# A change to a kernel

A Trainium2 kernel in Tile for eight cores. Each change is traced through the code before it is run; then its result is given, and at the end why.

## The inputs

From the reference program:

~~~python
kernel_name = 'mk_seq_postln_d1_jaxref_r4_5dc73c'
_drawn_inputs = setup_float32
def setup_float32(seed: int=0):
    np.random.seed(seed)
    _w = jnp.asarray
    def _L0_attn_setup():
        import jax, jax.numpy as jnp
        import numpy as np
        B, L, D = (8, 1024, 256)
        key = jax.random.key(0)
        k1, k2, k3, k4, k5 = jax.random.split(key, 5)
        s = 1.0 / np.sqrt(D)
        return {'x': jax.random.normal(k1, (B, L, D), dtype=jnp.float32), 'Wg': jax.random.uniform(k2, (1, D), dtype=jnp.float32, minval=-s, maxval=s), 'bg': jax.random.uniform(k3, (1,), dtype=jnp.float32, minval=-s, maxval=s), 'Wout': jax.random.uniform(k4, (D, D), dtype=jnp.float32, minval=-s, maxval=s), 'bout': jax.random.uniform(k5, (D,), dtype=jnp.float32, minval=-s, maxval=s)}
    _L0_attn_in = _L0_attn_setup()
    def _L0_ffn_setup():
        import jax, jax.numpy as jnp
        import numpy as np
        DIM = 256
        def _reference_tuple_inner(x, W_r, W_k, W_v, mu_r, mu_k):
            B, T, C = x.shape
            x_prev = jnp.concatenate([jnp.zeros((B, 1, C), x.dtype), x[:, :-1, :]], axis=1)
            xr = mu_r * x + (1.0 - mu_r) * x_prev
            xk = mu_k * x + (1.0 - mu_k) * x_prev
            r = jax.nn.sigmoid(jnp.einsum('btc,dc->btd', xr, W_r))
            k = jnp.einsum('btc,dc->btd', xk, W_k)
            k_act = jnp.square(jax.nn.relu(k))
            out = r * jnp.einsum('btc,dc->btd', k_act, W_v)
            new_state = x[:, -1, :]
            return (out, new_state)
        key = jax.random.key(0)
        ks = jax.random.split(key, 6)
        B, T, C = (8, 512, DIM)
        x = jax.random.normal(ks[0], (B, T, C), dtype=jnp.float32)
        s = 1.0 / np.sqrt(C)
        W_r = jax.random.uniform(ks[1], (C, C), jnp.float32, -s, s)
        W_k = jax.random.uniform(ks[2], (C, C), jnp.float32, -s, s)
        W_v = jax.random.uniform(ks[3], (C, C), jnp.float32, -s, s)
        mu_r = jax.random.uniform(ks[4], (C,), jnp.float32)
        mu_k = jax.random.uniform(ks[5], (C,), jnp.float32)
        return {'x': x, 'W_r': W_r, 'W_k': W_k, 'W_v': W_v, 'mu_r': mu_r, 'mu_k': mu_k}
    _L0_ffn_in = _L0_ffn_setup()
    _d = {'L0_attn_x': _L0_attn_in['x'], 'L0_attn_Wg': _L0_attn_in['Wg'], 'L0_attn_bg': _L0_attn_in['bg'], 'L0_attn_Wout': _L0_attn_in['Wout'], 'L0_attn_bout': _L0_attn_in['bout'], 'L0_ffn_W_r': _L0_ffn_in['W_r'], 'L0_ffn_W_k': _L0_ffn_in['W_k'], 'L0_ffn_W_v': _L0_ffn_in['W_v'], 'L0_ffn_mu_r': _L0_ffn_in['mu_r'], 'L0_ffn_mu_k': _L0_ffn_in['mu_k']}
    _x0 = _d['L0_attn_x']
    _d['L0_attn_x'] = jax.random.normal(jax.random.fold_in(jax.random.key(0), 1), (2, 2048, 256), dtype=_x0.dtype)
    del _x0
    return _d
def setup_float32(seed=0):
    import zlib
    import numpy as np
    out = dict(_drawn_inputs(seed))
    spreads = {}
    factors = {'L0_ffn_W_r': 3.084, 'L0_ffn_mu_r': 6.452}
    for name, (base, spread) in spreads.items():
        noise = np.random.default_rng([zlib.crc32(name.encode()), seed]).standard_normal(out[name].shape)
        drawn = base * np.exp(spread * noise) if base else spread * noise
        out[name] = jnp.asarray(drawn.astype(out[name].dtype))
    for name, factor in factors.items():
        out[name] = (out[name] * factor).astype(out[name].dtype)
    return out
def setup_inputs():
    return {k: jnp.asarray(v).astype(jnp.bfloat16) for k, v in setup_float32(0).items()}
~~~

## The kernel

This version passes the check below.

~~~python
from contextlib import ExitStack
from concourse import bass, mybir
from concourse.libnrt import (
    PhysicalAddress,
    get_dma_mask_from_physical,
    logical_to_physical_core_id,
)
from concourse.masks import make_identity
BF = mybir.dt.bfloat16
F32 = mybir.dt.float32
ACT = mybir.ActivationFunctionType
OP = mybir.AluOpType
POOL = mybir.EngineType.Pool
SP = mybir.EngineType.SP
NODE = 128
P = 128
T = 512
C = 256
NT = 4
EPS = 1e-5
N_WARM = 4
def input_shard_spec():
    return {"L0_attn_x": ("core_a", ("core_b", "hbm"), None)}
def _phys(node_id_4):
    return [logical_to_physical_core_id(lg, node_id_4, trn_type="TRN2") for lg in range(NODE)]
def _mask(src, dst, taken, n):
    free = get_dma_mask_from_physical(src, dst) & ~taken
    es = [e for e in range(16) if free >> e & 1][:n]
    assert len(es) == n
    return sum(1 << e for e in es)
def kernel(tc, ins, outs):
    nc = tc.nc
    x = ins["L0_attn_x"]
    out = outs[0]
    n_arms = NODE if _phys(0) == _phys(1) else 4 * NODE
    H = T // 2
    with ExitStack() as es:
        cst = es.enter_context(tc.sbuf_pool(name="cst", bufs=1))
        sb = es.enter_context(tc.sbuf_pool(name="sb", bufs=1))
        wk = es.enter_context(tc.sbuf_pool(name="wk", bufs=8))
        ps = es.enter_context(tc.psum_pool(name="ps", bufs=1))
        es.enter_context(
            tc.manual_schedule(
                engines={
                    mybir.EngineType.PE,
                    mybir.EngineType.Activation,
                    mybir.EngineType.DVE,
                    mybir.EngineType.Pool,
                }
            )
        )
        def bank(shape, dt, name, at):
            return ps.tile(shape, dt, name=name, tag=at)
        rcvE = sb.tile([7, C], BF, name="rcvE")
        rcvP = sb.tile([6, 2], F32, name="rcvP")
        rcvX = sb.tile([1, C], BF, name="rcvX")
        dumE = sb.tile([1, 6, C], BF, name="dumE")
        dumP = sb.tile([6, 2], F32, name="dumP")
        dumX = sb.tile([1, C], BF, name="dumX")
        gat = [sb.tile([P, 8, C], BF, name=f"gat{j}") for j in range(NT)]
        o = [sb.tile([P, C], BF, name=f"o{j}") for j in range(NT)]
        xn = sb.tile([P, NT, C], BF, name="xn")
        xv = x[0].rearrange("(j p) c -> p j c", p=P)
        for i in range(2):
            nc.sync.dma_start(out=xn[:, 2 * i : 2 * i + 2, :], in_=xv[:, 2 * i : 2 * i + 2, :])
        wg = cst.tile([P, 2], BF, name="wg")
        bg = cst.tile([P, 1], BF, name="bg")
        wnat = {}
        mus = {}
        def load_w(k):
            w = cst.tile([P, 2, C], BF, name="n_" + k)
            nc.sync.dma_start(out=w[:], in_=ins[k].rearrange("(h p) c -> p h c", p=P))
            wnat[k] = w
        def load_mu(k):
            m = cst.tile([P, 2], BF, name="b_" + k)
            nc.sync.dma_start(out=m[:], in_=ins[k].rearrange("(h p) -> p h", p=P))
            mus[k] = m
        load_w("L0_attn_Wout")
        load_w("L0_ffn_W_k")
        load_mu("L0_ffn_mu_k")
        load_mu("L0_ffn_mu_r")
        load_w("L0_ffn_W_r")
        load_w("L0_ffn_W_v")
        warm = cst.tile([P, T], BF, name="warm")
        nc.vector.memset(warm[:], 0.0)
        scr = cst.tile([P, 1], F32, name="scr")
        nc.scalar.activation(scr[:], warm[:, 0:1], ACT.Sigmoid)
        nc.gpsimd.dma_start(out=wg[:], in_=ins["L0_attn_Wg"][0].rearrange("(h p) -> p h", p=P))
        nc.gpsimd.dma_start(out=bg[:], in_=ins["L0_attn_bg"][None, :].broadcast_to([P, 1]))
        imp = cst.tile([P, H], BF, name="imp")
        nc.vector.memset(imp[:, P:H], 0.0)
        make_identity(nc, imp[:, 0:P])
        ident = imp[:, 0:P]
        nc.vector.memset(rcvE[:], 0.0)
        nc.vector.memset(rcvP[:], 1.0)
        nc.vector.memset(rcvX[:], 0.0)
        ones = cst.tile([1, P], BF, name="ones")
        nc.vector.memset(ones[:], 1.0)
        cAc = sb.tile([7, T], BF, name="cAc")
        nc.vector.memset(cAc[:], 1.0)
        mhalf = cst.tile([P, 2], F32, name="mhalf")
        nc.vector.memset(mhalf[:], -0.5)
        wps = bank([P, T], F32, "wps", "w")
        def warm_pe(t, n, w=T):
            for _ in range(n):
                nc.tensor.matmul(t[:, 0:w], warm[:, 0:P], warm[:, 0:w], start=True, stop=True)
        warm_pe(wps, N_WARM)
        with tc.collective(
            replica_groups=[list(range(8))],
            shared_outs=[t[:] for t in (rcvE, rcvP, rcvX, dumE, dumP, dumX, *gat)],
            sems=6 + NT,
        ) as cc:
            semE, semP, semX = cc.sems[0:3]
            semL = cc.sems[3]
            semG = cc.sems[4:]
            def arms(engines):
                for arm in tc.SwitchCoreId(engines, n=n_arms):
                    phys = _phys(arm.node_id_4 & 1)
                    r = arm.logical % 8
                    yield phys, arm.logical - r, r
            def send(phys, src, dst, out_ap, in_ap, sem, mask):
                pa = PhysicalAddress.from_phys(phys[dst])
                cc.remote_dma(
                    out_ap, in_ap, remote_sem=sem, local_sem=semL, pid=pa.pnc, routing_id=pa.rid, dma_engine_mask=mask
                )
            nc.sync.dma_start(out=rcvE[6:7, :], in_=ins["L0_attn_bout"][None, :])
            xT = sb.tile([P, 2, T], BF, name="xT")
            wgb = cst.tile([P, 2, P], BF, name="wgb")
            fbg = cst.tile([P, 2], F32, name="fbg")
            for h in range(2):
                nc.gpsimd.tensor_copy(wgb[:, h, :], wg[:, h : h + 1].broadcast_to([P, P]))
            nc.gpsimd.tensor_scalar(fbg[:, 1:2], bg[:], -1.0, None, OP.mult)
            nc.gpsimd.tensor_copy(fbg[:, 0:1], bg[:])
            for t in range(2):
                for h in range(2):
                    pt = bank([P, H], BF, f"pt{t}{h}", f"y{2 * t + h}")
                    for i in range(2):
                        nc.tensor.transpose(pt[:, i * P : (i + 1) * P], xn[:, 2 * t + i, h * P : (h + 1) * P], ident)
                    cp = nc.scalar.copy if h == 0 else nc.vector.tensor_copy
                    cp(xT[:, h, t * H : (t + 1) * H], pt[:])
            def w_transpose(k, at):
                pt = bank([P, 2, C], BF, "wpt" + k, at)
                for i in range(2):
                    for q in range(2):
                        nc.tensor.transpose(pt[:, i, q * P : (q + 1) * P], wnat[k][:, q, i * P : (i + 1) * P], ident)
                return pt
            wop = w_transpose("L0_attn_Wout", "r0")
            woT = cst.tile([P, 2, C], BF, name="woT")
            nc.vector.tensor_copy(woT[:], wop[:])
            a = sb.tile([P, T], F32, name="a")
            g = sb.tile([P, NT], F32, name="g")
            def gate(t):
                z = bank([P, H], F32, f"z{t}", f"r{1 + t}")
                for h in range(2):
                    nc.tensor.matmul(z[:], wgb[:, h, :], xT[:, h, t * H : (t + 1) * H], start=h == 0, stop=h == 1)
                nc.scalar.activation(a[:, t * H : (t + 1) * H], z[:], ACT.Sigmoid, bias=fbg[:, 1:2], scale=-1.0)
            gate(0)
            zc = bank([P, NT], F32, "zc", "w")
            for j in range(NT):
                for h in range(2):
                    nc.tensor.matmul(
                        zc[:, j : j + 1], xT[:, h, j * P : (j + 1) * P], wg[:, h : h + 1], start=h == 0, stop=h == 1
                    )
            nc.scalar.activation(g[:], zc[:], ACT.Sigmoid, bias=fbg[:, 0:1])
            gate(1)
            A = [sb.tile([P, H if j % 2 == 0 else P], BF, name=f"A{j}") for j in range(NT)]
            for j in range(NT):
                lo = j * P
                n = A[j].shape[1]
                nc.vector.tensor_tensor_scan(A[j][:], a[:, lo : lo + n], imp[:, 0:n], 0.0, OP.mult, OP.add)
            xw = sb.tile([P, NT, C], BF, name="xw")
            for j in range(NT):
                xp = bank([P, C], F32, f"xp{j}", f"r{j}" if j < 3 else "w")
                for h in range(2):
                    nc.tensor.matmul(xp[:], xT[:, h, j * P : (j + 1) * P], woT[:, h, :], start=h == 0, stop=h == 1)
                nc.scalar.mul(xw[:, j, :], xp[:], g[:, j : j + 1])
            y = [bank([P, C], F32, f"y{j}", f"y{j}") for j in range(NT)]
            def acc(j, lhsT, rhs, start=False):
                nc.tensor.matmul(y[j][:], lhsT, rhs, start=start, stop=True, skip_group_check=True)
            def dec(i, j):
                off = (j - i) * P
                return A[i][:, off : off + P]
            sc = sb.tile([1, 2, 6], BF, name="sc")
            nc.gpsimd.tensor_copy(sc[:, 0, :], a[0:1, 0:1].broadcast_to([1, 6]))
            pa = sb.tile([1, 1], F32, name="pa")
            cb = sb.tile([1, 1], F32, name="cb")
            nc.gpsimd.tensor_tensor(pa[:], a[0:1, 0:1], a[0:1, H : H + 1], OP.mult)
            nc.gpsimd.tensor_tensor(
                sc[:, 1, :], pa[:].broadcast_to([1, 6]), A[0][0:1, H - 1 : H].broadcast_to([1, 6]), OP.mult
            )
            m12 = {}
            def mu_split(mk):
                mc = cst.tile([P, 2], F32, name="mc_" + mk)
                md = cst.tile([P, 2], F32, name="md_" + mk)
                nc.gpsimd.tensor_copy(mc[:], mus[mk][:])
                nc.gpsimd.tensor_scalar(md[:], mc[:], -1.0, 1.0, OP.mult, OP.add)
                m12[mk] = (mc, md)
            mu_split("L0_ffn_mu_k")
            nc.gpsimd.tensor_tensor(cb[:], a[0:1, H : H + 1], A[2][0:1, H - 1 : H], OP.mult)
            mu_split("L0_ffn_mu_r")
            def resid(j):
                acc(j, ident, xn[:, j, :], start=True)
            resid(0)
            resid(1)
            acc(0, dec(0, 0), xw[:, 0, :])
            acc(1, dec(0, 1), xw[:, 0, :])
            bc = bank([6, T], F32, "bc", "r1")
            nc.tensor.matmul(bc[:, 0:H], sc[:, 0, :], A[0][0:1, :], start=True, stop=True)
            nc.tensor.matmul(bc[:, H:T], sc[:, 1, :], A[2][0:1, :], start=True, stop=True)
            pp = sb.tile([6, 1], F32, name="pp")
            nc.vector.tensor_copy(pp[:], bc[:, T - 1 : T])
            ewA = bank([1, C], F32, "ewA", "r0")
            nc.tensor.matmul(ewA[:], A[0][:, H - 1 : H], xw[:, 0, :], start=True, stop=False)
            nc.tensor.matmul(ewA[:], A[1][:, P - 1 : P], xw[:, 1, :], start=False, stop=True)
            payEA = sb.tile([1, C], BF, name="payEA")
            nc.vector.tensor_scalar(payEA[:], ewA[:], cb[:], None, OP.mult)
            ew = bank([1, C], F32, "ew", "r2")
            nc.tensor.matmul(ew[:], A[2][:, H - 1 : H], xw[:, 2, :], start=True, stop=False)
            nc.tensor.matmul(ew[:], A[3][:, P - 1 : P], xw[:, 3, :], start=False, stop=True)
            payEB = sb.tile([1, C], BF, name="payEB")
            nc.scalar.copy(payEB[:], ew[:])
            payA = sb.tile([1, C], BF, name="payA")
            nc.scalar.mul(payA[:], ewA[:], a[0:1, H : H + 1])
            acc(1, dec(1, 1), xw[:, 1, :])
            wkp = w_transpose("L0_ffn_W_k", "w")
            resid(2)
            resid(3)
            for j in (2, 3):
                for i in range(2, j + 1):
                    acc(j, dec(i, j), xw[:, i, :])
            wrp = w_transpose("L0_ffn_W_r", "r2")
            for phys, base, r in arms([POOL]):
                s, me = r % 4, base + r
                b4 = base + r - s
                taken = 0
                for d in (1, 2):
                    dst = b4 + (s + d) % 4
                    m = _mask(phys[me], phys[dst], taken, 1)
                    taken |= m
                    tgt = rcvP if s + d < 4 else dumP
                    n = 4 if d == 1 else 2
                    send(phys, me, dst, tgt[6 - n : 6, d - 1 : d], pp[0:n, :], semP, m)
                masks = []
                for d in (1, 2, 3):
                    dst = b4 + (s + d) % 4
                    masks.append(_mask(phys[me], phys[dst], taken, 1))
                    taken |= masks[-1]
                for half, pay in enumerate((payEA, payEB)):
                    for d in (1, 2, 3):
                        row = 2 * (d - 1) + half
                        tgt = rcvE[row : row + 1, :] if s + d < 4 else dumE[0:1, row, :]
                        send(phys, me, b4 + (s + d) % 4, tgt, pay[:], semE, masks[d - 1])
            wk1 = cst.tile([P, 2, C], BF, name="wk1")
            wk2 = cst.tile([P, 2, C], BF, name="wk2")
            wr1 = cst.tile([P, 2, C], BF, name="wr1")
            wr2 = cst.tile([P, 2, C], BF, name="wr2")
            wvT = cst.tile([P, 2, C], BF, name="wvT")
            def evac_k1(i):
                nc.vector.tensor_scalar(wk1[:, i, :], wkp[:, i, :], m12["L0_ffn_mu_k"][0][:, i : i + 1], None, OP.mult)
            evac_k1(0)
            nc.scalar.mul(wk1[:, 1, :], wkp[:, 1, :], m12["L0_ffn_mu_k"][0][:, 1:2])
            for i in range(2):
                nc.scalar.mul(wk2[:, i, :], wkp[:, i, :], m12["L0_ffn_mu_k"][1][:, i : i + 1])
            for m, w in enumerate((wr1, wr2)):
                for i in range(2):
                    nc.scalar.mul(w[:, i, :], wrp[:, i, :], m12["L0_ffn_mu_r"][m][:, i : i + 1])
            cc.wait_inc(semP, 2, acquire=[rcvP[:], dumP[:]])
            for lo in (0, H):
                nc.vector.tensor_scalar(
                    cAc[0:6, lo : lo + H], bc[:, lo : lo + H], rcvP[:, 0:1], rcvP[:, 1:2], OP.mult, OP.mult
                )
            cc.wait_inc(semE, 6, acquire=[rcvE[:], dumE[:]])
            def corr(j):
                acc(j, cAc[:, j * P : (j + 1) * P], rcvE[:])
            corr(0)
            corr(1)
            for j in (2, 3):
                acc(j, A[2][0:1, (j - 2) * P : (j - 1) * P], payA[:])
            corr(2)
            corr(3)
            wvp = w_transpose("L0_ffn_W_v", "w")
            nc.scalar.copy(wvT[:], wvp[:])
            wps2 = bank([P, T], F32, "wps2", "r0")
            warm_pe(wps2, 5)
            x1 = sb.tile([P, NT, C], BF, name="x1")
            x1T = sb.tile([P, 2, T + 2], BF, name="x1T")
            st1 = {}
            def bn1(j):
                st = wk.tile([P, 6], F32, name="st")
                nc.vector.bn_stats(st[:], y[j][:])
                st1[j] = st
            def ag1(j):
                mv = wk.tile([P, 2], F32, name="mv")
                nc.vector.bn_aggr(mv[:], st1[j][:])
                st1[j] = mv
            def ve1(j):
                mv = st1[j]
                ve = wk.tile([P, 1], F32, name="ve")
                rs = wk.tile([P, 1], F32, name="rs")
                nc.vector.tensor_scalar(ve[:], mv[:, 1:2], EPS, None, OP.add)
                nc.gpsimd.tensor_tensor(rs[:], ve[:], mhalf[:, 0:1], OP.pow)
                st1[j] = (mv[:, 0:1], rs[:])
            def norm1(j):
                m, rs = st1[j]
                nc.vector.tensor_scalar(x1[:, j, :], y[j][:], m, rs, OP.subtract, OP.mult)
            pts = {}
            def tr1(j, cp):
                pts[j] = bank([P, 2, P], BF, "x1pt", ("r2", "r0", "r1", "r2")[j])
                for h in range(2):
                    nc.tensor.transpose(pts[j][:, h, :], x1[:, j, h * P : (h + 1) * P], ident)
                if cp is not None:
                    ev1(j, cp)
            def ev1(j, cp):
                cp(x1T[:, :, 2 + j * P : 2 + (j + 1) * P], pts[j][:])
            def send_x():
                for phys, base, r in arms([POOL]):
                    s, me = r % 4, base + r
                    dst = base + r - s + (s + 1) % 4
                    tgt = rcvX if s < 3 else dumX
                    send(phys, me, dst, tgt[:], x1[P - 1 : P, 3, :], semX, _mask(phys[me], phys[dst], 0, 1))
            def halo():
                cc.wait_inc(semX, 1, acquire=[rcvX[:], dumX[:]])
                hp = bank([P, 2], F32, "hp", "r2")
                for h in range(2):
                    nc.tensor.matmul(hp[:, h : h + 1], rcvX[:, h * P : (h + 1) * P], ones[:, 0:1], start=True, stop=True)
                nc.vector.tensor_copy(x1T[:, :, 1:2], hp[:])
            kps, rps, kas, rgs, vps, st2, y2s = {}, {}, {}, {}, {}, {}, {}
            where = {0: ("y1", "w"), 1: ("y0", "r0"), 2: ("y3", "r1"), 3: ("y0", "r0")}
            where_v = {1: "y2", 2: "r2", 3: "y3", 0: "r1"}
            def mm_k(j, parts=(0, 1), kr=(0, 1)):
                srcs = [[x1T[:, h, 2 - p + j * P : 2 - p + (j + 1) * P] for h in range(2)] for p in range(2)]
                if 0 in parts and 0 in kr:
                    kps[j] = bank([P, 2, P], F32, "kp", where[j][0])
                    rps[j] = bank([P, C], F32, "rp", where[j][1])
                def mm(out_, lhsT, rhs, first):
                    nc.tensor.matmul(out_, lhsT, rhs, start=first, stop=True, skip_group_check=True)
                for p in parts if 0 in kr else ():
                    for q in range(2):
                        for h in range(2):
                            w = (wk1, wk2)[p]
                            mm(kps[j][:, q, :], w[:, h, q * P : (q + 1) * P], srcs[p][h], p == 0 and q == 0 and h == 0)
                for p in parts if 1 in kr else ():
                    for h in range(2):
                        mm(rps[j][:], srcs[p][h], (wr1, wr2)[p][:, h, :], p == 0 and h == 0)
            def dve_k(j):
                kr = wk.tile([P, 2, P], BF, name="kr")
                ka = wk.tile([P, 2, P], BF, name="ka")
                nc.scalar.activation(kr[:], kps[j][:], ACT.Relu)
                nc.vector.tensor_tensor(ka[:], kr[:], kr[:], OP.mult)
                kas[j] = ka
            def act_k(j):
                kr = wk.tile([P, 2, P], BF, name="kr")
                ka = wk.tile([P, 2, P], BF, name="ka")
                nc.scalar.activation(kr[:], kps[j][:], ACT.Relu)
                nc.scalar.activation(ka[:], kr[:], ACT.Square)
                kas[j] = ka
            def act_r(j):
                rg = wk.tile([P, C], F32, name="rg")
                nc.scalar.activation(rg[:], rps[j][:], ACT.Sigmoid)
                rgs[j] = rg
            def mm_v(j):
                vp = bank([P, C], F32, "vp", where_v[j])
                for q in range(2):
                    nc.tensor.matmul(vp[:], kas[j][:, q, :], wvT[:, q, :], start=q == 0, stop=q == 1)
                vps[j] = vp
            def dve_y1(j):
                rv = wk.tile([P, C], BF, name="rv")
                nc.vector.tensor_tensor(rv[:], vps[j][:], rgs[j][:], OP.mult)
                y2s[j] = rv
            def dve_add(j):
                y2 = wk.tile([P, C], BF, name="y2")
                nc.vector.tensor_tensor(y2[:], y2s[j][:], x1[:, j, :], OP.add)
                y2s[j] = y2
            def dve_bn(j):
                st = wk.tile([P, 6], F32, name="st")
                nc.vector.bn_stats(st[:], y2s[j][:])
                st2[j] = st
            def dve_ag(j):
                mv = wk.tile([P, 2], F32, name="mv")
                nc.vector.bn_aggr(mv[:], st2[j][:])
                st2[j] = mv
            def dve_ve(j, act=False):
                mv = st2[j]
                ve = wk.tile([P, 1], F32, name="ve")
                rs = wk.tile([P, 1], F32, name="rs")
                nm = None
                nc.vector.tensor_scalar(ve[:], mv[:, 1:2], EPS, None, OP.add)
                nc.gpsimd.tensor_tensor(rs[:], ve[:], mhalf[:, 0:1], OP.pow)
                if act:
                    mn = wk.tile([P, 1], F32, name="mn")
                    nm = wk.tile([P, 1], F32, name="nm")
                    nc.vector.tensor_scalar(mn[:], mv[:, 0:1], -1.0, None, OP.mult)
                    nc.gpsimd.tensor_tensor(nm[:], mn[:], rs[:], OP.mult)
                st2[j] = (mv, rs, nm)
            def norm2(j):
                mv, rs, nm = st2[j]
                if nm is None:
                    nc.vector.tensor_scalar(o[j][:], y2s[j][:], mv[:, 0:1], rs[:], OP.subtract, OP.mult)
                else:
                    nc.scalar.activation(o[j][:], y2s[j][:], ACT.Identity, bias=nm[:], scale=rs[:])
            HP = P // 2
            PIECES = {
                1: ((semG[1], 0, HP), (semG[5], HP, P)),
                2: ((semG[2], 0, P),),
                3: ((semG[3], 0, P),),
                0: ((semG[0], 0, HP), (semG[4], HP, P)),
            }
            def send_o(*tiles):
                for phys, base, r in arms([POOL]):
                    me = base + r
                    if r:
                        for j, (sem, lo, hi) in ((j, piece) for j in tiles for piece in PIECES[j]):
                            send(
                                phys, me, base, gat[j][lo:hi, r, :], o[j][lo:hi, :], sem,
                                get_dma_mask_from_physical(phys[me], phys[base]),
                            )
            ca, cv = nc.scalar.copy, nc.vector.tensor_copy
            bn1(0)
            ag1(0)
            bn1(1)
            ve1(0)
            ag1(1)
            ve1(1)
            bn1(2)
            norm1(0)
            tr1(0, ca)
            ag1(2)
            norm1(1)
            tr1(1, ca)
            ve1(2)
            bn1(3)
            ag1(3)
            ve1(3)
            mm_k(0, (0,))
            mm_k(1, kr=(0,))
            norm1(2)
            tr1(2, None)
            norm1(3)
            dve_k(1)
            ev1(2, ca)
            mm_k(1, kr=(1,))
            act_r(1)
            tr1(3, ca)
            send_x()
            mm_v(1)
            mm_k(2, kr=(0,))
            act_k(2)
            halo()
            mm_k(2, kr=(1,))
            dve_y1(1)
            act_r(2)
            dve_add(1)
            dve_bn(1)
            dve_ag(1)
            dve_ve(1)
            mm_k(3, kr=(0,))
            act_k(3)
            mm_v(2)
            mm_k(0, (1,), kr=(0,))
            act_k(0)
            mm_k(3, kr=(1,))
            mm_v(3)
            act_r(3)
            mm_k(0, (1,), kr=(1,))
            act_r(0)
            mm_v(0)
            dve_y1(2)
            norm2(1)
            send_o(1)
            dve_add(2)
            dve_bn(2)
            dve_y1(3)
            dve_ag(2)
            dve_add(3)
            dve_ve(2)
            dve_bn(3)
            dve_y1(0)
            dve_ag(3)
            norm2(2)
            send_o(2)
            dve_add(0)
            dve_ve(3)
            dve_bn(0)
            dve_ag(0)
            norm2(3)
            send_o(3)
            dve_ve(0)
            norm2(0)
            send_o(0)
            outv = out.rearrange("b (s j p) c -> j p (b s) c", s=4, j=NT, p=P)
            for phys, base, r in arms([POOL, SP]):
                if r == 0:
                    total = sum(get_dma_mask_from_physical(phys[base + q], phys[base]).bit_count() for q in range(1, 8))
                    for j in (1, 2, 3, 0):
                        nc.sync.dma_start(out=outv[j, :, 0, :], in_=o[j][:])
                        for sem, lo, hi in PIECES[j]:
                            cc.wait_inc(sem, total, acquire=[gat[j][lo:hi]])
                            nc.sync.dma_start(out=outv[j, lo:hi, 1:8, :], in_=gat[j][lo:hi, 1:8, :])
                nloc = 9
                if r:
                    per = get_dma_mask_from_physical(phys[base + r], phys[base]).bit_count()
                    nloc += per * sum(len(v) for v in PIECES.values())
                cc.wait_inc(
                    semL, nloc, block_collective=True,
                    acquire_for_writing=[pp[:], payEA[:], payEB[:], x1[:], *(t[:] for t in o)],
                )
~~~

## The check

Each version is built for the chip and then run in the instruction-level simulator with its race detector on. The run must end, and the outputs must be finite and agree with the reference within bounds. A version can fail by a data race, a semaphore race, a deadlock, NaN or inf, wrong values, a read of memory that it has not written, or a refusal by the build. The simulator fills memory that was never written with NaN and refuses most reads of bytes that still belong to an earlier tile. Tile gives a tile its slot at its first write; tiles of one tag take their slots in the order in which the code first writes them, while other ready work may be reordered; a deadlock over slots is found when the kernel is built.

## Change 1, to the kernel above

~~~diff
--- before.py
+++ after.py
@@ -108,7 +108,7 @@
         with tc.collective(
             replica_groups=[list(range(8))],
             shared_outs=[t[:] for t in (rcvE, rcvP, rcvX, dumE, dumP, dumX, *gat)],
-            sems=6 + NT,
+            sems=4 + 2 * NT,
         ) as cc:
             semE, semP, semX = cc.sems[0:3]
             semL = cc.sems[3]
@@ -320,7 +320,7 @@
                     send(phys, me, dst, tgt[:], x1[P - 1 : P, 3, :], semX, _mask(phys[me], phys[dst], 0, 1))
             def halo():
                 cc.wait_inc(semX, 1, acquire=[rcvX[:], dumX[:]])
-                hp = bank([P, 2], F32, "hp", "r2")
+                hp = bank([P, 2], F32, "hp", "y2")
                 for h in range(2):
                     nc.tensor.matmul(hp[:, h : h + 1], rcvX[:, h * P : (h + 1) * P], ones[:, 0:1], start=True, stop=True)
                 nc.vector.tensor_copy(x1T[:, :, 1:2], hp[:])
@@ -398,13 +398,11 @@
                     nc.vector.tensor_scalar(o[j][:], y2s[j][:], mv[:, 0:1], rs[:], OP.subtract, OP.mult)
                 else:
                     nc.scalar.activation(o[j][:], y2s[j][:], ACT.Identity, bias=nm[:], scale=rs[:])
+            outv = out.rearrange("b (s j p) c -> j p (b s) c", s=4, j=NT, p=P)
+            def store_own(j):
+                nc.scalar.dma_start(out=outv[j, :, 0, :], in_=o[j][:])
             HP = P // 2
-            PIECES = {
-                1: ((semG[1], 0, HP), (semG[5], HP, P)),
-                2: ((semG[2], 0, P),),
-                3: ((semG[3], 0, P),),
-                0: ((semG[0], 0, HP), (semG[4], HP, P)),
-            }
+            PIECES = {j: ((semG[2 * j], 0, HP), (semG[2 * j + 1], HP, P)) for j in range(NT)}
             def send_o(*tiles):
                 for phys, base, r in arms([POOL]):
                     me = base + r
@@ -445,54 +443,56 @@
             mm_v(1)
             mm_k(2, kr=(0,))
             act_k(2)
-            halo()
+            dve_y1(1)
+            dve_add(1)
             mm_k(2, kr=(1,))
-            dve_y1(1)
             act_r(2)
-            dve_add(1)
             dve_bn(1)
             dve_ag(1)
-            dve_ve(1)
             mm_k(3, kr=(0,))
             act_k(3)
             mm_v(2)
+            dve_ve(1)
+            halo()
+            dve_y1(2)
             mm_k(0, (1,), kr=(0,))
             act_k(0)
             mm_k(3, kr=(1,))
+            act_r(3)
             mm_v(3)
-            act_r(3)
-            mm_k(0, (1,), kr=(1,))
-            act_r(0)
-            mm_v(0)
-            dve_y1(2)
             norm2(1)
             send_o(1)
             dve_add(2)
             dve_bn(2)
+            mm_k(0, (1,), kr=(1,))
+            act_r(0)
+            mm_v(0)
+            store_own(1)
             dve_y1(3)
             dve_ag(2)
+            dve_ve(2)
             dve_add(3)
-            dve_ve(2)
+            dve_y1(0)
             dve_bn(3)
-            dve_y1(0)
-            dve_ag(3)
             norm2(2)
             send_o(2)
+            store_own(2)
+            dve_ag(3)
             dve_add(0)
             dve_ve(3)
             dve_bn(0)
             dve_ag(0)
+            dve_ve(0)
             norm2(3)
             send_o(3)
-            dve_ve(0)
+            store_own(3)
             norm2(0)
             send_o(0)
-            outv = out.rearrange("b (s j p) c -> j p (b s) c", s=4, j=NT, p=P)
+            store_own(0)
             for phys, base, r in arms([POOL, SP]):
                 if r == 0:
                     total = sum(get_dma_mask_from_physical(phys[base + q], phys[base]).bit_count() for q in range(1, 8))
                     for j in (1, 2, 3, 0):
-                        nc.sync.dma_start(out=outv[j, :, 0, :], in_=o[j][:])
                         for sem, lo, hi in PIECES[j]:
                             cc.wait_inc(sem, total, acquire=[gat[j][lo:hi]])
                             nc.sync.dma_start(out=outv[j, lo:hi, 1:8, :], in_=gat[j][lo:hi, 1:8, :])
~~~

### Trace

1. The hunks in order.
   - `sems=4 + 2 * NT`: 12 semaphores, previously 10; `semG = cc.sems[4:]` has 8.
   - `hp` goes from tag `r2` to tag `y2`.
   - `outv` is defined earlier. New `store_own(j)` issues `nc.scalar.dma_start` from `o[j]` to `outv[j, :, 0, :]`.
   - `PIECES` becomes two halves per tile, on `semG[2*j]` and `semG[2*j+1]`.
   - The tail is reordered: `halo()` moves after `mm_v(2)` and `dve_ve(1)`; `dve_y1`, `dve_ve`, `act_r` and `norm2` calls move; four `store_own` calls are added.
   - The final arm loses its SP store of `o[j]`.

2. Semaphore indices. Do all pieces have a distinct semaphore? j=0 uses 0,1; j=1 uses 2,3; j=2 uses 4,5; j=3 uses 6,7. The list `cc.sems[4:12]` has exactly 8, and `semE, semP, semX` and `semL` take sems 0 to 3. No two pieces share one.

3. Gather counts. For each piece a core r sends with the full mask from r to base, and the receiver waits for `total`, the sum of those mask bit counts over q = 1..7. Tiles 2 and 3 used to send one piece of 128 partitions and now send 0:64 and 64:128. The receiver iterates the same `PIECES[j]`, acquires `gat[j][lo:hi]` and stores `outv[j, lo:hi, 1:8, :]`. The halves are disjoint and together cover 128 partitions, so the row coverage is complete.

4. Local count. `nloc` starts at 9: 2 sends on `semP`, 6 on `semE`, 1 on `semX`, each with a one-engine mask. For r ≠ 0 it adds `per * sum(len(v) ...)`, now `per * 8`, and `send_o` over four tiles issues 8 sends of `per` engines. For r = 0 there are none and 9 stands. The formula follows the dictionary, which closes this count.

5. Tag `y2`. Its writers in code order are `pt10`, `y[2]`, `vp` of tile 1 (`where_v[1]` is `y2`), then `hp`. `mm_v(1)` precedes `halo()`. The last reader of that `vp` is `dve_y1(1)`, moved ahead of `halo()`. Does `hp` wait for something behind itself? DVE runs `dve_y1(1)`, `dve_add(1)`, `dve_bn(1)`, `dve_ag(1)`, the `ve` of tile 1, then the `hp` copy. `dve_y1(1)` needs `mm_v(1)` and `act_r(1)`, both earlier. PE reaches `hp` after `mm_v(2)`, so there is no cycle.

6. Tag `r2` without `hp`, in the tail: `x1pt` of tile 0, `x1pt` of tile 3, then `vp` of tile 2. The last waits for `tr1(3, ca)` on ACT, which was issued before `act_k(2)`. That chain resolves.

7. The halo column. `hp` is copied into `x1T[:, :, 1:2]`. Who reads column 1? The sources start at `2 - p + j * P`, so only p=1, j=0 does. The readers are `mm_k(0, (1,), kr=(0,))` and `mm_k(0, (1,), kr=(1,))`, both after `halo()`. `mm_k(2, kr=(1,))`, now ahead of it, starts at column 257 for p=1; `mm_k(3, kr=(0,))` starts at 385. Neither meets an unwritten column. `send_x()` remains before the `semX` wait on every core, and its input is `x1` tile 3, which depends on no halo; neighbours cannot wait on each other in a ring.

8. `hp` writes two columns with `start=True` each. By the Trainium skill's PSUM page, such a matmul clears bits over the bank, not data, so column 0 keeps its value when column 1 is written. The bank belongs to `hp` alone at that time, and `y1` and `w`, which hold the half-done sums of tile 0, are other banks.

9. Remaining PSUM tags. `kp` of 2 in `y3` is freed by `act_k(2)`, before `vp` of 3. `kp` of 3 in `y0` follows `kp` of 1, freed by the Relu of `dve_k(1)`. `rp` of 3 in `r0` follows `rp` of 1, freed by `act_r(1)`. `vp` of 0 in `r1` follows `rp` of 2, freed by `act_r(2)`. Each release precedes its waiter on the engine queues: ACT runs `act_k(2)`, `act_r(2)`, `act_k(3)`, `act_k(0)`, `act_r(3)`, `act_r(0)`, while PE runs the matching matmuls in a compatible order. `act_r(3)` needs `mm_k(3, kr=(1,))`, which is before it.

10. Names in the moved DVE work. `dve_y1(2)` needs `vps[2]` and `rgs[2]`: `mm_v(2)` and `act_r(2)` precede. `dve_y1(3)` has `mm_v(3)` and `act_r(3)`; `dve_y1(0)` has `mm_v(0)` and `act_r(0)`. Each `dve_ve(j)` comes after `dve_ag(j)`, and each `norm2(j)` after `dve_ve(j)`. `dve_bn(3)` follows `dve_add(3)`. Tags `st`, `mv`, `ve`, `rs` each see 4 + 4 = 8 allocations in 8 slots, so nothing is recycled.

11. Pool order: `send_x`, pow of 1, `send_o(1)`, pow of 2, `send_o(2)`, pow of 3, pow of 0, `send_o(3)`, `send_o(0)`. Each send has its `norm2` input produced from an earlier pow, so Pool is never blocked on a later Pool instruction.

12. `store_own` on ACT. Is the DMA legal there? The skill's DMA page lists ACT as an HWDGE issuer; the copy is SBUF to DRAM without a cast. `o[j]` is written by `norm2(j)` first, and Tile orders a DMA's read after it. ACT's first store follows `act_r(0)`, its last compute: even a stalled store delays only the other stores. The remote sends only read `o[j]` too.

13. `store_own` has lost the `r == 0` guard, so all eight cores write row 0 of their `out`. Would a core r ≠ 0 overwrite core 0's row? That happens only if `outs[0]` is one buffer shared by cores. The kernel moves results to core 0 by remote DMA into `gat` rather than by writing rows of `out` directly, which fits a separate `out` per core; the declaration is not printed. For r = 0 the row is its own data as before, and the SP stores cover 1:8, disjoint from row 0.

14. Removed block: the SP store of `o[j]` carried its own dependency on `norm2(j)`; `store_own` carries the same one, and no other wait left with it.

15. Weighing: no certain fault appears. The riskiest new access is the unguarded `outv[j, :, 0, :]` store on cores other than 0, open only to the extent that `out` might be shared; next is `hp` in `y2`, closed by `dve_y1(1)` standing before `halo()`. The forecast is that the version passes.

Verdict before the run: it passes the check (chance of passing: 82 in 100).

### Result

The version passed the check.

## Why change 1 passed

A near version deadlocked:

~~~text
concourse.bass_interp.DeadlockException: Deadlock detected!
Tile hp_5080 (needed by I-5081, InstMatmult from kernel.py::325) is waiting for a slot of tag 'r2' of pool 'ps' (bufs=1); all of that tag's slots are held by vp_5072.
If the tiles on a line above must be live at the same time, raise bufs= for their tag or give some of them another tag.
Core 0, ins I-5082, InstMatmult from kernel.py::325 deadlocked waiting for instruction I-5081, InstMatmult from kernel.py::325 to start in instruction I-5082
Core 0, ins I-5083, InstTensorCopy from kernel.py::326 deadlocked waiting for instruction I-5081, InstMatmult from kernel.py::325 to complete in instruction I-5083
[cut]
~~~

From that version to this one:

~~~diff
--- before.py
+++ after.py
@@ -321,5 +321,5 @@
             def halo():
                 cc.wait_inc(semX, 1, acquire=[rcvX[:], dumX[:]])
-                hp = bank([P, 2], F32, "hp", "r2")
+                hp = bank([P, 2], F32, "hp", "y2")
                 for h in range(2):
                     nc.tensor.matmul(hp[:, h : h + 1], rcvX[:, h * P : (h + 1) * P], ones[:, 0:1], start=True, stop=True)
~~~

The riskiest place is the slot that `hp` takes now that `halo()` stands after `mm_v(2)`. Pool `ps` has `bufs=1`, so a tag's next tile needs the previous tile's last reader finished.

In the near version `hp` used `r2`, which `where_v[2]` also gives to `vp` of tile 2. That tile's reader is `dve_y1(2)`, written after `halo()`. DVE is listed in `tc.manual_schedule` and is a strict FIFO, so `dve_y1(2)` sits behind the copy `nc.vector.tensor_copy(x1T[:, :, 1:2], hp[:])`. The copy needs the `hp` matmuls, they need `r2`, and `r2` needs `dve_y1(2)`: a cycle. The message shows part of it: I-5081 wants `r2`, held by `vp_5072`, and I-5083, an InstTensorCopy, waits on I-5081. Its printed part does not name `dve_y1(2)`; the code does.

With `hp = bank([P, 2], F32, "hp", "y2")` the previous holder is `vp` of tile 1. Its reader `dve_y1(1)` is issued on DVE before the copy, and its inputs from `mm_v(1)` and `act_r(1)` precede `hp` too.

The first kernel could keep `hp` on `r2` because `halo()` came before `mm_v(2)`; the holder then was `x1pt` of tile 3, released by `tr1(3, ca)` on ACT. The deciding rule, slot release against queue order, comes from the code and the message.

The trace in hindsight. Step 5 decided it: it lists the `y2` tiles and puts `dve_y1(1)` ahead of the `hp` copy on DVE. Step 6 covers `r2` only without `hp`, so the cycle that the old tag would have made is left unstated.

The recount agrees: 12 semaphores, 8 pieces, 9 local counts before the gather, source columns 257 and 385, 8 allocations in 8 slots.

Step 13 rested on `out` being separate per core, whose declaration is not printed. The run reported no race or wrong value from the unguarded `store_own`, which settles that doubt for the checker; on a chip it is not run.

To carry over. When a block that allocates a single-slot PSUM tag moves later in a manual schedule, find the tag's new previous holder and check that its last reader is queued before the moved block's own instruction on that same engine.
